# A change to a kernel

A Trainium2 kernel in Tile. Each change is traced through the code before it is run; then its result is given, and at the end why.

## The kernel

This version passes the check below.

~~~python
from contextlib import ExitStack
import concourse.bass as bass
import concourse.tile as tile
from concourse import mybir
from concourse.bass import ts
from concourse.masks import make_identity
from concourse._compat import with_exitstack
F32 = mybir.dt.float32
F32R = mybir.dt.float32r
BF16 = mybir.dt.bfloat16
I32 = mybir.dt.int32
AF = mybir.ActivationFunctionType
ALU = mybir.AluOpType
AX = mybir.AxisListType
PSUM = bass.MemoryType.PSUM
P = 128
EPS = 1e-5
NEG = -1e30
HD = 8
HB = 32
SHIFT = 96
EB = 256
@with_exitstack
def attn_moe_kernel(
    ctx: ExitStack,
    tc: tile.TileContext,
    x: bass.AP,
    wq: bass.AP,
    wk: bass.AP,
    wv: bass.AP,
    wo: bass.AP,
    b_out: bass.AP,
    wr: bass.AP,
    shared: bass.AP,
    routed: bass.AP,
    rope: bass.AP,
    out: bass.AP,
):
    nc = tc.nc
    B, T, D = x.shape
    KC = D // P
    TT = T // P
    NT = B * TT
    NH = D // HD
    NSEL = routed.shape[0] // P
    WR = routed.shape[1]
    I = WR // 3 // KC
    IC = I // P
    WS = shared.shape[1]
    IS = WS // 3 // KC
    ISC = IS // P
    G = 4
    NKV = NH // G
    NK = NKV * HD
    NC = NKV // G
    J = 3
    NS = -(-NKV // J)
    KR = SHIFT + 2 * J
    QSCALE = HD**-0.5
    FT = 4
    NTOK = NT * P
    ET = EB // P
    RW = 4
    NBLK = (2 * NTOK - NSEL) // EB + NSEL
    const = ctx.enter_context(tc.tile_pool(name="const", bufs=1))
    keep = ctx.enter_context(tc.tile_pool(name="keep", bufs=1))
    dram = ctx.enter_context(
        tc.tile_pool(name="dram", bufs=1, space=bass.MemoryType.DRAM)
    )
    small = ctx.enter_context(tc.tile_pool(name="small", bufs=4))
    shared_pool = ctx.enter_context(tc.tile_pool(name="shared", bufs=1))
    ps_mm = ctx.enter_context(tc.tile_pool(name="ps_mm", bufs=5, space=PSUM))
    ps_tp = ctx.enter_context(tc.tile_pool(name="ps_tp", bufs=2, space=PSUM))
    ps_av = ctx.enter_context(tc.tile_pool(name="ps_av", bufs=1, space=PSUM))
    early = ExitStack()
    aconst = early.enter_context(tc.tile_pool(name="aconst", bufs=1))
    work = early.enter_context(tc.tile_pool(name="work", bufs=2))
    xs = keep.tile([P, NT, D], F32, name="xs")
    records = keep.tile([P, NT, 2, RW], I32, name="records")
    rows = dram.tile([NTOK, D], F32, name="rows")
    slots = dram.tile([NSEL * NTOK, RW], I32, name="slots")
    results = dram.tile([2 * NTOK + P, D], F32, name="results")
    shared_out = dram.tile([NTOK, D], F32, name="shared_out")
    ident = const.tile([P, P], F32, name="ident")
    make_identity(nc, ident)
    def load_x(b):
        nc.sync.dma_start(
            out=xs[:, ts(b, TT), :], in_=x[b].rearrange("(t p) d -> p t d", p=P)
        )
    load_x(0)
    wqkv = aconst.tile([P, KC, D + 2 * NK], F32, name="wqkv")
    for w, lo, n in ((wq, 0, D), (wk, D, NK), (wv, D + NK, NK)):
        nc.scalar.dma_start(
            out=wqkv[:, :, lo : lo + n], in_=w.rearrange("(k p) n -> p k n", p=P)
        )
    ropes = aconst.tile([P, 2, TT, HD], F32, name="ropes")
    nc.scalar.dma_start(out=ropes, in_=rope)
    for b in range(1, B):
        load_x(b)
    wo_sb = aconst.tile([P, KC, D], F32, name="wo_sb")
    nc.scalar.dma_start(out=wo_sb, in_=wo.rearrange("(k p) n -> p k n", p=P))
    bias = aconst.tile([P, D], F32, name="bias")
    nc.scalar.dma_start(out=bias, in_=b_out.partition_broadcast(P))
    wr_sb = const.tile([P, KC, NSEL], F32, name="wr_sb")
    nc.scalar.dma_start(out=wr_sb, in_=wr)
    mask = aconst.tile([P, P], BF16, name="mask")
    nc.gpsimd.memset(mask, 0.0)
    nc.gpsimd.affine_select(
        out=mask,
        in_=mask,
        pattern=[[-1, P]],
        compare_op=ALU.is_ge,
        fill=NEG,
        base=0,
        channel_multiplier=1,
    )
    ident_b = aconst.tile([P, P], BF16, name="ident_b")
    nc.vector.tensor_copy(ident_b, ident)
    ident_r = aconst.tile([P, P], F32R, name="ident_r")
    nc.vector.tensor_copy(ident_r, ident)
    order = const.tile([P, NSEL], F32, name="order")
    for e in range(NSEL):
        nc.gpsimd.memset(order[:, e : e + 1], float(NSEL - e))
    ones = const.tile([P, P], BF16, name="ones")
    before = const.tile([P, P], BF16, name="before")
    nc.gpsimd.memset(ones, 1.0)
    nc.gpsimd.affine_select(
        out=before,
        in_=ones,
        pattern=[[1, P]],
        compare_op=ALU.is_gt,
        fill=0.0,
        base=0,
        channel_multiplier=-1,
    )
    upto = const.tile([P, NSEL, NSEL], F32, name="upto")
    nc.gpsimd.memset(upto, 1.0)
    nc.gpsimd.affine_select(
        out=upto,
        in_=upto,
        pattern=[[1, NSEL], [-1, NSEL]],
        compare_op=ALU.is_ge,
        fill=0.0,
        base=0,
        channel_multiplier=0,
    )
    def counter(name, n, step, by_partition=0):
        i = const.tile([P, n], I32, name=f"{name}_i")
        nc.gpsimd.iota(i, pattern=[[step, n]], base=0, channel_multiplier=by_partition)
        f = const.tile([P, n], F32, name=name)
        nc.vector.tensor_copy(f, i)
        return f
    region0 = counter("region0", NSEL, NTOK)
    fills = counter("fills", NTOK // EB, EB)
    blocks = counter("blocks", NBLK, 1)
    cum = const.tile([P, NT + 1, NSEL], BF16, name="cum")
    nc.vector.memset(cum[:, 0, :], 0.0)
    place1 = aconst.tile([P, J, 1], F32, name="place1")
    nc.gpsimd.memset(place1[SHIFT:P], 1.0)
    for sign, base in ((1, 0), (-1, 1)):
        nc.gpsimd.affine_select(
            out=place1[SHIFT:P],
            in_=place1[SHIFT:P],
            pattern=[[-2 * sign, J], [0, 1]],
            compare_op=ALU.is_ge,
            fill=0.0,
            base=base,
            channel_multiplier=sign,
        )
    qAs, ksts, v_aug = [], [], []
    for i in range(3):
        t = aconst.tile([P, NS * G, T], F32R, name=f"qA_{i}")
        nc.vector.memset(t[:, (NS - 1) * G :, :].bitcast(F32), 0.0)
        qAs.append(t)
        t = aconst.tile([P, NKV, T], F32R, name=f"kst_{i}")
        nc.vector.memset(t[0:SHIFT].bitcast(F32), 0.0)
        for k0 in range(0, NKV, J):
            n = min(J, NKV - k0)
            nc.scalar.copy(
                t[SHIFT:P, k0 : k0 + n, :], place1[SHIFT:P, 0:n, :].to_broadcast([P - SHIFT, n, T])
            )
        ksts.append(t)
    for i in range(3 * TT):
        t = aconst.tile([P, NKV, 32], F32, name=f"v_aug{i}")
        nc.gpsimd.memset(t, 0.0)
        nc.gpsimd.memset(t[:, :, HD : HD + 1], 1.0)
        v_aug.append(t)
    half = const.tile([P, FT], F32, name="half")
    nc.gpsimd.memset(half, -0.5)
    ws_sb = const.tile([P, WS], F32, name="ws_sb")
    per = NSEL * NTOK // P
    unused = aconst.tile([P, per, RW], I32, name="unused")
    nc.gpsimd.memset(unused, 0)
    nc.gpsimd.iota(
        unused[:, :, 1], pattern=[[0, per]], base=2 * NTOK, channel_multiplier=1
    )
    nc.gpsimd.memset(records, 0)
    nc.gpsimd.iota(
        records[:, :, :, 0], pattern=[[P, NT], [0, 2]], base=0, channel_multiplier=1
    )
    nc.gpsimd.iota(
        records[:, :, :, 1], pattern=[[2, NT], [1, 2]], base=0, channel_multiplier=2 * NT
    )
    def moments(mv, i, src):
        st = small.tile([P, 6], F32, tag="st", name="st")
        nc.vector.bn_stats(st, src)
        nc.vector.bn_aggr(mv[:, i, :], st)
    def rstd(mv, n):
        r = small.tile([P, n], F32, tag=f"rstd{n}", name="r")
        nc.gpsimd.tensor_scalar(r, mv[:, :, 1], EPS, None, ALU.add)
        nc.gpsimd.tensor_tensor(r, r, half[:, 0:n], ALU.pow)
        return r
    def normed(dst, src, mv, r, i):
        nc.vector.tensor_scalar(
            dst, src, mv[:, i, 0:1], r[:, i : i + 1], ALU.subtract, ALU.mult
        )
    timeline = []
    def at(when, step, *args):
        timeline.append((when, len(timeline), step, args))
    held = {}
    def clear_slots():
        nc.scalar.dma_start(out=slots.rearrange("(p r) c -> p r c", p=P), in_=unused)
    def load_shared():
        nc.scalar.dma_start(out=ws_sb, in_=shared)
    def norm1(b):
        mv = small.tile([P, TT, 2], F32, tag="mv1", name=f"mv1_{b}", bufs=2)
        for tt in range(TT):
            moments(mv, tt, xs[:, b * TT + tt, :])
        r = rstd(mv, TT)
        for tt in range(TT):
            xn = work.tile([P, D], F32, tag="xn", name=f"xn{b}_{tt}")
            normed(xn, xs[:, b * TT + tt, :], mv, r, tt)
            held["xn", b, tt] = xn
    def transposed(b, tt):
        xn = held.pop(("xn", b, tt))
        pt = ps_tp.tile([P, KC, P], F32, tag="tp", name=f"pxn{b}_{tt}")
        for k in range(KC):
            nc.tensor.transpose(pt[:, k, :], xn[:, ts(k, P)], ident)
        xnT = work.tile([P, KC, P], F32, tag="xnT", name=f"xnT{b}_{tt}", bufs=1)
        nc.scalar.copy(xnT, pt)
        held["xnT", b, tt] = xnT
    NHK = (D + NK) // HD
    H2 = HD // 2
    def project(b, tt):
        xnT = held.pop(("xnT", b, tt))
        pq = ps_tp.tile([P, D + 2 * NK], F32, tag="tp", name=f"pq{b}_{tt}")
        for k in range(KC):
            nc.tensor.matmul(
                pq,
                lhsT=xnT[:, k, :],
                rhs=wqkv[:, k, :],
                start=(k == 0),
                stop=(k == KC - 1),
            )
        nc.scalar.copy(
            v_aug[b % 3 * TT + tt][:, :, 0:HD],
            pq[:, D + NK :].rearrange("p (h d) -> p h d", d=HD),
        )
        heads = pq[:, 0 : D + NK].rearrange("p (h d) -> p h d", d=HD)
        ra = work.tile([P, NHK, HD], F32, tag="ra", name=f"ra{b}_{tt}", bufs=1)
        rb = work.tile([P, NHK, HD], F32, tag="rb", name=f"rb{b}_{tt}", bufs=1)
        cos, sin = ropes[:, 0, tt, :], ropes[:, 1, tt, :]
        nc.vector.tensor_tensor(
            ra, heads, cos.unsqueeze(1).to_broadcast([P, NHK, HD]), ALU.mult
        )
        for to, of in ((0, H2), (H2, 0)):
            nc.vector.tensor_tensor(
                rb[:, :, to : to + H2],
                heads[:, :, of : of + H2],
                sin[:, to : to + H2].unsqueeze(1).to_broadcast([P, NHK, H2]),
                ALU.mult,
            )
        full = work.tile([P, NHK, HD], F32, tag="full", name=f"full{b}_{tt}")
        nc.gpsimd.tensor_tensor(full, ra, rb, ALU.add)
        qs = work.tile([P, NS * G, J * HB], F32R, tag="qs", name=f"qs{b}_{tt}", bufs=1)
        ks = work.tile([P, NKV * HB], F32R, tag="ks", name=f"ks{b}_{tt}")
        held["qs", b, tt] = full, qs, ks
    def split(b, tt, i):
        full, qs, ks = held["qs", b, tt]
        if i == 0:
            to = ks.rearrange("p (h b a d) -> p h b a d", b=2, a=2, d=HD)
            of = full[:, NH:, :].unsqueeze(2).to_broadcast([P, NKV, 2, HD])
            pairs = [(to[:, :, :, 0, :], to[:, :, :, 1, :], of)]
        else:
            c, b2 = divmod(i - 1, 2)
            n = heads_in(c)
            to = qs[:, ts(c, G), 0 : n * HB].rearrange(
                "p g (j a b d) -> p j g a b d", a=2, b=2, d=HD
            )
            of = full[:, c * J * G : (c * J + n) * G, :].rearrange(
                "p (j g) d -> p j g d", g=G
            )
            pairs = [(to[:, :, :, 0, b2, :], to[:, :, :, 1, b2, :], of)]
        for low, high, of in pairs:
            nc.gpsimd.tensor_copy(high, of)
            nc.gpsimd.tensor_tensor(low, of, high, ALU.subtract)
    def heads_in(c):
        return min(J, NKV - c * J)
    def keysT(b, tt):
        ks = held["qs", b, tt][2]
        if tt == 0:
            held["kA", b] = work.tile(
                [SHIFT, NS, T], F32R, tag="kA", name=f"kA{b}", bufs=1
            )
        kA = held["kA", b]
        pt = ps_tp.tile([P, NS, P], F32, tag="tp", name=f"pkT{b}_{tt}")
        for c in range(NS):
            n = heads_in(c) * HB
            nc.tensor.matmul(
                pt[0:n, c, :],
                lhsT=ks[:, c * SHIFT : c * SHIFT + n],
                rhs=ident_r,
                start=True,
                stop=True,
            )
        whole = NKV // J
        nc.vector.tensor_copy(kA[:, 0:whole, ts(tt, P)], pt[0:SHIFT, 0:whole, :])
        if whole < NS:
            nc.vector.tensor_copy(kA[0:n, whole, ts(tt, P)], pt[0:n, whole, :])
    def keys_apart(b):
        kA, kst = held.pop(("kA", b)), ksts[b % 3]
        for j in range(J):
            n = len(range(j, NKV, J))
            part = slice(HB * j, HB * j + HB)
            nc.sync.dma_start(
                out=kst[part, j:NKV:J, :].bitcast(F32), in_=kA[part, 0:n, :].bitcast(F32)
            )
    def queriesT(b, tt, c):
        qs = held["qs", b, tt][1]
        n = heads_in(c) * HB
        pt = ps_tp.tile([P, G, P], F32, tag="tp", name=f"pqT{b}_{tt}_{c}")
        for g in range(G):
            nc.tensor.matmul(
                pt[0:n, g, :],
                lhsT=qs[:, c * G + g, 0:n],
                rhs=ident_r,
                start=True,
                stop=True,
            )
        nc.scalar.copy(qAs[b % 3][0:n, ts(c, G), ts(tt, P)], pt[0:n])
    def maxima_of(b, tt):
        width = (tt + 1) * P
        for c in range(NS):
            per = min(512 // width, heads_in(c))
            for k0 in range(0, heads_in(c), per):
                nk = min(per, heads_in(c) - k0)
                ng = 512 // (nk * width)
                for g0 in range(0, G, ng):
                    yield c, c * J + k0, nk, g0, ng
    def maxima(b, tt, c, k0, nk, g0, ng):
        qA, kst = qAs[b % 3], ksts[b % 3]
        if ("nmx", b, tt) not in held:
            held["nmx", b, tt] = small.tile(
                [P, NKV, G], F32, tag="nmx", name=f"nmx{b}_{tt}", bufs=2
            )
        nmx = held["nmx", b, tt]
        width = (tt + 1) * P
        sc = ps_mm.tile([P, ng, nk, width], F32, tag="mm", name="sc")
        for g in range(ng):
            nc.tensor.matmul(
                sc[:, g, :, :],
                lhsT=qA[0:SHIFT, c * G + g0 + g, ts(tt, P)],
                rhs=kst[0:SHIFT, k0 : k0 + nk, 0:width],
                start=True,
                stop=False,
            )
            nc.tensor.matmul(
                sc[:, g, :, width - P :],
                lhsT=ident_b,
                rhs=mask.unsqueeze(1).to_broadcast([P, nk, P]),
                start=False,
                stop=True,
            )
        nc.vector.tensor_reduce(
            nmx[:, k0 : k0 + nk, g0 : g0 + ng].rearrange("p k g -> p g k"),
            sc,
            AX.X,
            ALU.max,
            negate=True,
        )
    def split_shift(b, tt):
        nmx = held.pop(("nmx", b, tt))
        nhl = small.tile([P, NKV, 2, G], F32R, tag="nhl", name=f"nhl{b}_{tt}", bufs=2)
        nc.vector.tensor_copy(nhl[:, :, 1, :], nmx)
        nc.vector.tensor_tensor(nhl[:, :, 0, :], nmx, nhl[:, :, 1, :], ALU.subtract)
        held["nhl", b, tt] = nhl
    def shiftT(b, tt):
        nhl = held.pop(("nhl", b, tt))
        pm = ps_tp.tile([2 * NH, P], F32, tag="tp", name=f"pm{b}_{tt}")
        nc.tensor.matmul(
            pm,
            lhsT=nhl.rearrange("p k a g -> p (k a g)"),
            rhs=ident_r,
            start=True,
            stop=True,
        )
        nm = work.tile([2 * NH, P], F32R, tag="nm", name=f"nm{b}_{tt}")
        nc.vector.tensor_copy(nm, pm)
        for c in range(NS):
            n = 2 * heads_in(c)
            lo = c * J * 2 * G
            nc.sync.dma_start(
                out=qAs[b % 3][SHIFT : SHIFT + n, ts(c, G), ts(tt, P)].bitcast(F32),
                in_=nm[lo : lo + n * G, :].bitcast(F32),
            )
    def weights_of(b, kv, s, t):
        sc = ps_mm.tile([P, G, P], F32, tag="mm", name="scT")
        nc.tensor.matmul(
            sc,
            lhsT=ksts[b % 3][0:KR, kv, ts(s, P)],
            rhs=qAs[b % 3][0:KR, ts(kv // J, G), ts(t, P)],
            start=True,
            stop=True,
        )
        e = work.tile([P, G, P], F32, tag="ex", name="ex", bufs=EX)
        nc.scalar.activation(e, sc, AF.Exp, scale=QSCALE)
        if s == t:
            nc.gpsimd.affine_select(
                out=e,
                in_=e,
                pattern=[[0, G], [1, P]],
                compare_op=ALU.is_ge,
                fill=0.0,
                base=0,
                channel_multiplier=-1,
            )
        held["ex", b, kv, s, t] = e
    def values(b, c, s, t):
        if s == 0:
            held["av", b, c, t] = ps_av.tile([P, 512], F32, tag="av", name=f"av{b}_{c}_{t}")
        av = held["av", b, c, t]
        for j in range(G):
            e = held.pop(("ex", b, c * G + j, s, t))
            nc.tensor.matmul(
                av[32 * j : 32 * j + 32, :],
                lhsT=v_aug[b % 3 * TT + s][:, c * G + j, :],
                rhs=e.rearrange("p g t -> p (g t)"),
                start=(s == 0),
                stop=(s == t),
            )
        if s == t:
            avs = work.tile([P, 512], F32, tag="avs", name="avs")
            nc.vector.tensor_copy(avs, held.pop(("av", b, c, t)))
            held["avs", b, c, t] = avs
    def softmaxed(b, c, t):
        avs = held.pop(("avs", b, c, t))
        if c == 0:
            held["cx", b, t] = work.tile([P, D], F32, tag="cx", name=f"cx{b}_{t}", bufs=4)
        cx = held["cx", b, t]
        pt = ps_tp.tile([P, G, G, 32], F32, tag="tp", name="pav")
        for g in range(G):
            nc.tensor.transpose(
                pt[:, g, :, :].rearrange("p j r -> p (j r)"), avs[:, ts(g, P)], ident
            )
        rs = small.tile([P, G, G], F32, tag="rs", name="rs")
        nc.vector.reciprocal(
            rs, pt[:, :, :, HD : HD + 1].rearrange("p g j x -> p g (j x)")
        )
        nc.vector.tensor_tensor(
            cx[:, ts(c, P)].rearrange("p (j g d) -> p g j d", j=G, g=G),
            pt[:, :, :, 0:HD],
            rs.unsqueeze(3).to_broadcast([P, G, G, HD]),
            ALU.mult,
        )
    def contextT(b, t):
        cx = held.pop(("cx", b, t))
        pt = ps_tp.tile([P, KC, P], F32, tag="tp", name=f"pcx{b}_{t}")
        for k in range(KC):
            nc.tensor.transpose(pt[:, k, :], cx[:, ts(k, P)], ident)
        cxT = work.tile([P, KC, P], F32, tag="cxT", name=f"cxT{b}_{t}")
        nc.scalar.copy(cxT, pt)
        held["cxT", b, t] = cxT
    def projected(b, t):
        cxT = held.pop(("cxT", b, t))
        py = ps_tp.tile([P, D], F32, tag="tp", name=f"py{b}_{t}")
        for k in range(KC):
            nc.tensor.matmul(
                py,
                lhsT=cxT[:, k, :],
                rhs=wo_sb[:, k, :],
                start=(k == 0),
                stop=(k == KC - 1),
            )
        if t == 0:
            held["y", b] = (
                work.tile([P, TT, D], F32, tag="y", name=f"y{b}", bufs=1),
                small.tile([P, TT, 2], F32, tag="mvy", name=f"mvy{b}", bufs=2),
            )
        y, mvy = held["y", b]
        nc.vector.tensor_tensor(y[:, t, :], py, bias, ALU.add)
        moments(mvy, t, y[:, t, :])
    def norm_y(g):
        y, mvy = held["y", g]
        r = rstd(mvy, TT)
        for i in range(TT):
            normed(y[:, i, :], y[:, i, :], mvy, r, i)
    def residual(g, i):
        y, n = held["y", g][0], g * TT + i
        nc.gpsimd.tensor_tensor(xs[:, n, :], xs[:, n, :], y[:, i, :], ALU.add)
    def norm2(g):
        del held["y", g]
        mv2 = small.tile([P, TT, 2], F32, tag="mv2", name=f"mv2_{g}", bufs=2)
        for i in range(TT):
            moments(mv2, i, xs[:, g * TT + i, :])
        r = rstd(mv2, TT)
        xn = shared_pool.tile([P, TT, D], F32, tag="x2n", name=f"x2n{g}")
        for i in range(TT):
            normed(xn[:, i, :], xs[:, g * TT + i, :], mv2, r, i)
        held["x2n", g] = xn
        nc.sync.dma_start(
            out=rows[g * T : (g + 1) * T, :].rearrange("(t p) d -> p t d", p=P), in_=xn
        )
    def tokensT(g, i):
        if i == 0:
            held["x2T", g] = shared_pool.tile(
                [P, KC, T], F32, tag="x2T", name=f"x2T{g}", bufs=3
            )
        pt = ps_tp.tile([P, KC, P], F32, tag="tp", name=f"px2{g}_{i}")
        for k in range(KC):
            nc.tensor.transpose(pt[:, k, :], held["x2n", g][:, i, ts(k, P)], ident)
        nc.scalar.copy(held["x2T", g][:, :, ts(i, P)], pt)
    def sel(name, n=NSEL):
        return small.tile([P, TT, n] if n else [P, TT], F32, tag=name, name=name, bufs=2)
    def wide(a):
        return a.unsqueeze(2).to_broadcast([P, TT, NSEL])
    def logits(g):
        pl = ps_tp.tile([P, TT, NSEL], F32, tag="tp", name=f"pl{g}")
        for i in range(TT):
            for k in range(KC):
                nc.tensor.matmul(
                    pl[:, i, :],
                    lhsT=held["x2T", g][:, k, ts(i, P)],
                    rhs=wr_sb[:, k, :],
                    start=(k == 0),
                    stop=(k == KC - 1),
                )
        s = sel("s")
        nc.scalar.activation(s, pl, AF.Exp, scale=-1.0)
        held["s", g] = s
    def best(s, k):
        m, eq, pr, hot = sel(f"m{k}", 0), sel("eq"), sel("pr", 0), sel(f"hot{k}")
        nc.vector.tensor_reduce(m, s, AX.X, ALU.max)
        nc.vector.tensor_tensor(eq, s, wide(m), ALU.is_equal)
        nc.vector.tensor_tensor(
            eq, eq, order.unsqueeze(1).to_broadcast([P, TT, NSEL]), ALU.mult
        )
        nc.vector.tensor_reduce(pr, eq, AX.X, ALU.max)
        nc.vector.tensor_tensor(hot, eq, wide(pr), ALU.is_equal)
        return m, hot
    def choose(g):
        s = held.pop(("s", g))
        nc.vector.tensor_scalar_add(s, s, 1.0)
        nc.vector.reciprocal(s, s)
        m1, hot1 = best(s, 1)
        nc.vector.scalar_tensor_tensor(s, hot1, -2.0, s, ALU.mult, ALU.add)
        m2, hot2 = best(s, 2)
        chosen = small.tile([P, TT, NSEL], BF16, tag="chosen", name="chosen", bufs=2)
        nc.vector.tensor_tensor(chosen, hot1, hot2, ALU.add)
        for i in range(TT):
            n = g * TT + i
            nc.vector.tensor_tensor(
                cum[:, n + 1, :], cum[:, n, :], chosen[:, i, :], ALU.add
            )
        held["hot", g] = hot1, hot2, chosen
        den = sel("den", 0)
        nc.vector.tensor_tensor(den, m1, m2, ALU.add)
        nc.vector.reciprocal(den, den)
        for k, m in enumerate((m1, m2)):
            weight = sel(f"weight{k}", 0)
            nc.vector.tensor_tensor(weight, m, den, ALU.mult)
            held["weight", g, k] = weight
    def places(g):
        hot1, hot2, chosen = held.pop(("hot", g))
        place = ps_tp.tile([P, TT, NSEL], F32, tag="tp", name=f"place{g}")
        for i in range(TT):
            n = g * TT + i
            nc.tensor.matmul(
                place[:, i, :], lhsT=before, rhs=chosen[:, i, :], start=True, stop=False
            )
            nc.tensor.matmul(
                place[:, i, :], lhsT=ones, rhs=cum[:, n, :], start=False, stop=True
            )
        row = sel("row")
        nc.vector.tensor_tensor(
            row, place, region0.unsqueeze(1).to_broadcast([P, TT, NSEL]), ALU.add
        )
        for k, hot in enumerate((hot1, hot2)):
            to_row = sel("to_row")
            nc.vector.tensor_tensor(to_row, hot, row, ALU.mult)
            to = small.tile([P, TT], I32, tag=f"to{k}", name=f"to{k}", bufs=2)
            row_of = sel("row_of", 0)
            nc.vector.tensor_reduce(row_of, to_row, AX.X, ALU.add)
            nc.vector.tensor_copy(to, row_of)
            held["to", g, k] = to
    def scatter(g, i):
        n = g * TT + i
        for k in range(2):
            record = records[:, n, k, :]
            nc.gpsimd.tensor_copy(
                record[:, 2:3].bitcast(F32), held["weight", g, k][:, i : i + 1]
            )
            put = nc.gpsimd.indirect_dma_start(
                out=slots,
                out_offset=bass.IndirectOffsetOnAxis(
                    ap=held["to", g, k][:, i : i + 1], axis=0
                ),
                in_=record,
                in_offset=None,
            )
            tc.declare_no_dep(put.ins, group="slots", reason="slots differ")
            tc.add_to_no_dep_group("slots", put.ins)
    def parts(w, ic):
        n = ic * P * KC
        gate, up = (
            w[:, lo : lo + n].rearrange("p (k i) -> p k i", k=KC) for lo in (0, n)
        )
        return gate, up, w[:, 2 * n :].rearrange("p (i d) -> p i d", d=D)
    def gate_up(w, ic, i, xT):
        gate, up, _ = parts(w, ic)
        gu = ps_mm.tile([P, 2, EB], F32, tag="mm", name="gu")
        for half, m in enumerate((gate, up)):
            for k in range(KC):
                nc.tensor.matmul(
                    gu[:, half, :],
                    lhsT=m[:, k, ts(i, P)],
                    rhs=xT[:, k, :],
                    start=(k == 0),
                    stop=(k == KC - 1),
                )
        return gu
    def down(w, ic, act, t):
        po = ps_mm.tile([P, D], F32, tag="mm", name="po")
        d = parts(w, ic)[2]
        for k in range(ic):
            nc.tensor.matmul(
                po,
                lhsT=act[:, k, ts(t, P)],
                rhs=d[:, k, :],
                start=(k == 0),
                stop=(k == ic - 1),
            )
        return po
    def shared_gate_up(b, i):
        if i == 0:
            held["act", b] = shared_pool.tile([P, ISC, T], F32, tag="sact", name=f"sact{b}")
        x2T = held["x2T", b]
        gu = gate_up(ws_sb, ISC, i, x2T)
        th = shared_pool.tile([P, T], F32, tag="th", name="th", bufs=2)
        nc.scalar.activation(th, gu[:, 0, :], AF.Tanh, scale=0.5)
        nc.vector.scalar_tensor_tensor(th, th, 1.0, gu[:, 0, :], ALU.add, ALU.mult)
        nc.vector.scalar_tensor_tensor(
            held["act", b][:, i, :], th, 0.5, gu[:, 1, :], ALU.mult, ALU.mult
        )
    def shared_down(b, t):
        po = down(ws_sb, ISC, held["act", b], t)
        if b == B - 1:
            nc.vector.tensor_copy(acc[:, b * TT + t, :], po)
            return
        ya = shared_pool.tile([P, D], F32, tag="ya", name=f"ya{b}_{t}", bufs=2)
        nc.vector.tensor_copy(ya, po)
        by_tile = shared_out.rearrange("(p n) d -> p n d", n=NT)
        nc.sync.dma_start(out=by_tile[:, b * TT + t, :], in_=ya)
    def shared_back():
        n = (B - 1) * TT
        nc.scalar.dma_start(
            out=acc[:, 0:n, :],
            in_=shared_out.rearrange("(p n) d -> p n d", n=NT)[:, 0:n, :],
        )
    def block_table():
        pc = ps_tp.tile([P, NSEL], F32, tag="tp", name="pc")
        nc.tensor.matmul(pc, lhsT=ones, rhs=cum[:, NT, :], start=True, stop=True)
        FB = NTOK // EB
        more = const.tile([P, NSEL, FB], F32, name="more")
        nc.vector.tensor_tensor(
            more,
            pc.unsqueeze(2).to_broadcast([P, NSEL, FB]),
            fills.unsqueeze(1).to_broadcast([P, NSEL, FB]),
            ALU.is_gt,
        )
        nb = const.tile([P, NSEL], F32, name="nb")
        nc.vector.tensor_reduce(nb, more, AX.X, ALU.add)
        nbs = nb.unsqueeze(1).to_broadcast([P, NSEL, NSEL])
        run = const.tile([P, NSEL, NSEL], F32, name="run")
        nc.vector.tensor_tensor(run, upto, nbs, ALU.mult)
        end = const.tile([P, NSEL], F32, name="end")
        nc.vector.tensor_reduce(end, run, AX.X, ALU.add)
        final = const.tile([P, 1], F32, name="final")
        nc.vector.tensor_scalar_add(final, end[:, NSEL - 1 : NSEL], -1.0)
        block = const.tile([P, NBLK], F32, name="block")
        nc.vector.tensor_scalar(block, blocks, final, None, ALU.min)
        shape = [P, NBLK, NSEL]
        def by_expert(a):
            return a.unsqueeze(1).to_broadcast(shape)
        def by_block(a):
            return a.unsqueeze(2).to_broadcast(shape)
        def summed(name, a):
            t = const.tile([P, NBLK], F32, name=name)
            nc.vector.tensor_reduce(t, a, AX.X, ALU.add)
            return t
        past = const.tile(shape, F32, name="past")
        nc.vector.tensor_tensor(past, by_expert(end), by_block(block), ALU.is_le)
        expert = summed("expert", past)
        which = const.tile([P, NBLK], I32, name="which")
        nc.vector.tensor_copy(which, expert)
        nc.vector.tensor_tensor(past, past, by_expert(nb), ALU.mult)
        start = summed("start", past)
        nc.vector.tensor_tensor(start, block, start, ALU.subtract)
        nc.vector.tensor_scalar_mul(start, start, float(EB))
        first = const.tile([P, NBLK], I32, name="first")
        nc.vector.scalar_tensor_tensor(
            first, expert, float(NTOK), start, ALU.mult, ALU.add
        )
        return which, first
    def gathered(dst, src, idx):
        nc.gpsimd.indirect_dma_start(
            out=dst,
            out_offset=None,
            in_=src,
            in_offset=bass.IndirectOffsetOnAxis(ap=idx, axis=0),
        )
    def number(engine, a, b, most):
        return engine.value_load(a[0:1, b : b + 1], min_val=0, max_val=most)
    def fetch_weights(b):
        held["w", b] = wpool.tile([P, 1, WR], F32, tag="w", name=f"w{b}")
        e = number(nc.sync, which, b, NSEL - 1)
        nc.sync.dma_start(
            out=held["w", b],
            in_=routed.rearrange("(e p) w -> p e w", p=P)[:, bass.ds(e, 1), :],
        )
    def fetch_records(b):
        held["of", b] = ffn.tile([P, ET, RW], I32, tag="of", name=f"of{b}", bufs=6)
        s = number(nc.gpsimd, first, b, NSEL * NTOK - EB)
        nc.gpsimd.dma_start(
            out=held["of", b],
            in_=slots[bass.ds(s, EB), :].rearrange("(p t) c -> p t c", t=ET),
        )
    def fetch_rows(b):
        held["xg", b] = [
            ffn.tile([P, D], F32, tag="xg", name=f"xg{b}_{t}", bufs=4 * ET)
            for t in range(ET)
        ]
        for t in range(ET):
            gathered(held["xg", b][t], rows, held["of", b][:, t, 0:1])
    def block_gate_up(w, xg, b):
        pt = ps_tp.tile([P, KC, EB], F32, tag="tp", name=f"pxg{b}")
        for t in range(ET):
            for k in range(KC):
                nc.tensor.transpose(pt[:, k, ts(t, P)], xg[t][:, ts(k, P)], ident)
        xgT = ffn.tile([P, KC, EB], F32, tag="xgT", name=f"xgT{b}")
        nc.scalar.copy(xgT, pt)
        act = ffn.tile([P, IC, EB], F32, tag="act", name=f"act{b}")
        for i in range(IC):
            gu = gate_up(w, IC, i, xgT)
            sg = ffn.tile([P, EB], F32, tag="sg", name="sg", bufs=3)
            nc.scalar.activation(sg, gu[:, 0, :], AF.Silu)
            nc.vector.tensor_tensor(act[:, i, :], sg, gu[:, 1, :], ALU.mult)
        return act
    def block_down(w, b, act):
        of = held.pop(("of", b))
        for t in range(ET):
            po = down(w, IC, act, t)
            y = ffn.tile([P, D], F32, tag="yb", name=f"yb{b}_{t}", bufs=4)
            nc.vector.tensor_scalar(y, po, of[:, t, 2:3].bitcast(F32), None, ALU.mult)
            nc.gpsimd.indirect_dma_start(
                out=results,
                out_offset=bass.IndirectOffsetOnAxis(ap=of[:, t, 1:2], axis=0),
                in_=y,
                in_offset=None,
            )
    def fetch_results(g):
        held["ye", g] = ffn.tile([P, FT, 2, D], F32, tag="ye", name=f"ye{g}", bufs=4)
        nc.sync.dma_start(
            out=held["ye", g],
            in_=results[0 : 2 * NTOK, :].rearrange("(p n k) d -> p n k d", n=NT, k=2)[
                :, ts(g, FT), :, :
            ],
        )
    def finish(g, tiles):
        some = slice(tiles[0], tiles[-1] + 1)
        y0, y1 = (held["ye", g][:, some, k, :] for k in range(2))
        lo, n = g * FT + tiles[0], len(tiles)
        a = acc[:, lo : lo + n, :]
        nc.gpsimd.tensor_tensor(y0, y0, y1, ALU.add)
        nc.vector.tensor_tensor(a, a, y0, ALU.add)
        mv3 = small.tile([P, n, 2], F32, tag="mv3", name=f"mv3_{g}", bufs=2)
        for j in range(n):
            moments(mv3, j, a[:, j, :])
        r = rstd(mv3, n)
        mr = small.tile([P, n], F32, tag="mr", name="mr", bufs=2)
        nc.vector.scalar_tensor_tensor(mr, mv3[:, :, 0], -1.0, r, ALU.mult, ALU.mult)
        for j in range(n):
            nc.scalar.activation(
                a[:, j, :], a[:, j, :], AF.Identity, scale=r[:, j : j + 1], bias=mr[:, j : j + 1]
            )
        nc.vector.tensor_tensor(a, a, xs[:, lo : lo + n, :], ALU.add)
        nc.sync.dma_start(
            out=out.rearrange("b (t p) d -> p (b t) d", p=P)[:, lo : lo + n, :], in_=a
        )
    EX = 9
    at(-0.9, clear_slots)
    at(-0.5, load_shared)
    for b in range(B):
        at(b - 1.98, norm1, b)
        for tt in range(TT):
            a = b - 1.95 + 0.45 * tt
            at(a, transposed, b, tt)
            at(a + 0.05, project, b, tt)
            for i in range(1 + 2 * NS):
                at(a + 0.09 + 0.03 * i, split, b, tt, i)
            at(a + 0.16, keysT, b, tt)
            for c in range(NS):
                at(a + 0.22 + 0.06 * c, queriesT, b, tt, c)
        at(b - 1.3, keys_apart, b)
        when = b - 0.98
        for tt in range(TT):
            for m in maxima_of(b, tt):
                at(when, maxima, b, tt, *m)
                when += 0.032
            at(when + 0.001, split_shift, b, tt)
            at(when + 0.03, shiftT, b, tt)
        unit = 0.98 / (NC * 3 * G)
        when = b
        for c in range(NC):
            for t in range(TT):
                for s in range(t + 1):
                    for j in range(G):
                        at(when, weights_of, b, c * G + j, s, t)
                        when += unit
                    at(when + 0.05, values, b, c, s, t)
                at(when + 0.1, softmaxed, b, c, t)
                if c == NC - 1:
                    at(when + 0.15, contextT, b, t)
                    at(when + 0.19, projected, b, t)
        last = b == B - 1
        a = b + (1.175 if last else 1.22)
        at(a, norm_y, b)
        for t in range(TT):
            at(a + 0.02 + 0.01 * t, residual, b, t)
        at(a + 0.07, norm2, b)
        for t in range(TT):
            at(a + 0.12 + 0.02 * t, tokensT, b, t)
        at(a + 0.16, logits, b)
        at(a + 0.2, choose, b)
        at(a + 0.26, places, b)
        for t in range(TT):
            at(a + 0.28 + 0.03 * t, scatter, b, t)
    spans = {b: (b + 1.45, b + 2.45) for b in range(B - 4)}
    spans[B - 4] = B - 2.55, B - 1.4
    spans[B - 3] = B - 1.4, B - 0.1
    spans[B - 2] = B, B + 0.8
    for b, (a, z) in spans.items():
        step = (z - a) / (ISC + 2 * TT)
        for i in range(ISC):
            at(a + step * i, shared_gate_up, b, i)
        for t in range(TT):
            at(a + step * (ISC + 2 * t), shared_down, b, t)
    def free_early():
        nonlocal acc, wpool, ffn
        early.close()
        late = ctx.enter_context(tc.tile_pool(name="late", bufs=1))
        acc = late.tile([P, NT, D], F32, name="acc")
        wpool = ctx.enter_context(tc.tile_pool(name="wpool", bufs=3))
        ffn = ctx.enter_context(tc.tile_pool(name="ffn", bufs=2))
    def make_table():
        nonlocal which, first
        which, first = block_table()
    acc = wpool = ffn = which = first = None
    AHEAD = 2
    at(B + 0.26, free_early)
    at(B + 0.44, make_table)
    at(B + 0.5, fetch_weights, 0)
    at(B + 0.51, fetch_weights, 1)
    for b in range(AHEAD + 1):
        at(B + 0.56 + 0.01 * b, fetch_records, b)
    for b in range(AHEAD):
        at(B + 0.6 + 0.01 * b, fetch_rows, b)
    with tc.manual_schedule():
        for _, _, step, args in sorted(timeline, key=lambda e: e[:2]):
            step(*args)
    pending = None
    for b in range(NBLK):
        if b + AHEAD + 1 < NBLK:
            fetch_records(b + AHEAD + 1)
        if b + AHEAD < NBLK:
            fetch_weights(b + AHEAD)
            fetch_rows(b + AHEAD)
        w = held.pop(("w", b))[:, 0, :]
        act = block_gate_up(w, held["xg", b], b)
        if pending is not None:
            block_down(*pending)
        pending = (w, b, act)
        if b == NBLK // 2:
            shared_back()
    block_down(*pending)
    for i in range(ISC):
        shared_gate_up(B - 1, i)
    for t in range(TT):
        shared_down(B - 1, t)
    NF = NT // FT
    for g in range(NF - 1):
        fetch_results(g)
        finish(g, range(FT))
    fetch_results(NF - 1)
    finish(NF - 1, range(FT - TT))
    finish(NF - 1, range(FT - TT, FT))
def _rope_constants(np, T, dim, theta=10000.0):
    f = np.float32
    inv = (f(1.0) / np.power(f(theta), np.arange(0, dim, 2, dtype=f) / f(dim))).astype(f)
    freqs = np.outer(np.arange(T, dtype=f), inv).astype(f)
    cos, sin = np.cos(freqs), np.sin(freqs)
    both = np.stack([np.concatenate([cos, cos], 1), np.concatenate([-sin, sin], 1)])
    return np.ascontiguousarray(
        both.reshape(2, T // 128, 128, dim).transpose(2, 0, 1, 3).astype(f)
    )
def kernel(**inputs):
    import numpy as np
    import concourse.bacc as bacc
    from concourse.bass_utils import run_bass_kernel_spmd as run
    def given(name):
        return np.asarray(inputs["L0_" + name])
    def rows_inner(w):
        u, o, i = w.shape
        return np.ascontiguousarray(w.reshape(u, o, i // 128, 128).transpose(0, 3, 2, 1))
    x = given("attn_x")
    D = x.shape[2]
    arrays = {"x": x}
    for name in ("Wq", "Wk", "Wv", "Wo", "b_out"):
        arrays[name] = given("attn_" + name)
    arrays["w_router"] = rows_inner(given("ffn_w_router")[None])[0]
    def laid_out(w):
        return rows_inner(w).transpose(1, 0, 2, 3).reshape(128, w.shape[0], -1)
    sg, su, sd = (given("ffn_" + name) for name in ("sg", "su", "sd"))
    one = [w.reshape(1, -1, D) for w in (sg, su)] + [sd.transpose(1, 0, 2).reshape(1, D, -1)]
    arrays["shared"] = np.concatenate([laid_out(w)[:, 0] for w in one], 1)
    three = [laid_out(given("ffn_" + name)) for name in ("wg", "wu", "wd")]
    arrays["routed"] = np.concatenate(three, 2).transpose(1, 0, 2).reshape(-1, three[0].shape[2] * 3)
    arrays["rope"] = _rope_constants(np, x.shape[1], HD)
    nc = bacc.Bacc("TRN2", target_bir_lowering=False, num_devices=1)
    fed, args = {}, []
    for name, a in arrays.items():
        a = np.ascontiguousarray(a)
        fed[f"in_{name}"] = a
        args.append(
            nc.dram_tensor(
                f"in_{name}", a.shape, mybir.dt.from_np(a.dtype), kind="ExternalInput"
            ).ap()
        )
    args.append(nc.dram_tensor("out_0", x.shape, F32, kind="ExternalOutput").ap())
    with tile.TileContext(nc) as tc:
        attn_moe_kernel(tc, *args)
    return run(nc, [fed], core_ids=[0]).results[0]["out_0"]
~~~

## The check

Each version is built for the chip and then run in the instruction-level simulator with its race detector on. The run must end, and the outputs must be finite and agree with the reference within bounds. A version can fail by a data race, a semaphore race, a deadlock, NaN or inf, wrong values, a read of memory that it has not written, or a refusal by the build. The simulator fills memory that was never written with NaN and refuses most reads of bytes that still belong to an earlier tile. Tile gives a tile its slot at its first write; tiles of one tag take their slots in the order in which the code first writes them, while other ready work may be reordered; a deadlock over slots is found when the kernel is built.

## Change 1, to the kernel above

~~~diff
--- before.py
+++ after.py
@@ -62,6 +62,7 @@
     ET = EB // P
     RW = 4
     NBLK = (2 * NTOK - NSEL) // EB + NSEL
+    NMOST = NBLK - NSEL // 2
     const = ctx.enter_context(tc.tile_pool(name="const", bufs=1))
     keep = ctx.enter_context(tc.tile_pool(name="keep", bufs=1))
     dram = ctx.enter_context(
@@ -710,7 +711,9 @@
         nc.vector.scalar_tensor_tensor(
             first, expert, float(NTOK), start, ALU.mult, ALU.add
         )
-        return which, first
+        used = const.tile([P, 1], I32, name="used")
+        nc.vector.tensor_copy(used, end[:, NSEL - 1 : NSEL])
+        return which, first, used
     def gathered(dst, src, idx):
         nc.gpsimd.indirect_dma_start(
             out=dst,
@@ -720,23 +723,23 @@
         )
     def number(engine, a, b, most):
         return engine.value_load(a[0:1, b : b + 1], min_val=0, max_val=most)
-    def fetch_weights(b):
-        held["w", b] = wpool.tile([P, 1, WR], F32, tag="w", name=f"w{b}")
+    def fetch_weights(b, kind="", bufs=3):
+        held["w", b] = wpool.tile([P, 1, WR], F32, tag=f"w{kind}", name=f"w{b}", bufs=bufs)
         e = number(nc.sync, which, b, NSEL - 1)
         nc.sync.dma_start(
             out=held["w", b],
             in_=routed.rearrange("(e p) w -> p e w", p=P)[:, bass.ds(e, 1), :],
         )
-    def fetch_records(b):
-        held["of", b] = ffn.tile([P, ET, RW], I32, tag="of", name=f"of{b}", bufs=6)
+    def fetch_records(b, kind="", bufs=6):
+        held["of", b] = ffn.tile([P, ET, RW], I32, tag=f"of{kind}", name=f"of{b}", bufs=bufs)
         s = number(nc.gpsimd, first, b, NSEL * NTOK - EB)
         nc.gpsimd.dma_start(
             out=held["of", b],
             in_=slots[bass.ds(s, EB), :].rearrange("(p t) c -> p t c", t=ET),
         )
-    def fetch_rows(b):
+    def fetch_rows(b, kind="", bufs=4):
         held["xg", b] = [
-            ffn.tile([P, D], F32, tag="xg", name=f"xg{b}_{t}", bufs=4 * ET)
+            ffn.tile([P, D], F32, tag=f"xg{kind}", name=f"xg{b}_{t}", bufs=bufs * ET)
             for t in range(ET)
         ]
         for t in range(ET):
@@ -768,7 +771,8 @@
                 in_offset=None,
             )
     def fetch_results(g):
-        held["ye", g] = ffn.tile([P, FT, 2, D], F32, tag="ye", name=f"ye{g}", bufs=4)
+        kind, bufs = ("_rest", 1) if g == NF - 1 else ("", 3)
+        held["ye", g] = wpool.tile([P, FT, 2, D], F32, tag=f"w{kind}", name=f"ye{g}", bufs=bufs)
         nc.sync.dma_start(
             out=held["ye", g],
             in_=results[0 : 2 * NTOK, :].rearrange("(p n k) d -> p n k d", n=NT, k=2)[
@@ -862,9 +866,9 @@
         wpool = ctx.enter_context(tc.tile_pool(name="wpool", bufs=3))
         ffn = ctx.enter_context(tc.tile_pool(name="ffn", bufs=2))
     def make_table():
-        nonlocal which, first
-        which, first = block_table()
-    acc = wpool = ffn = which = first = None
+        nonlocal which, first, used
+        which, first, used = block_table()
+    acc = wpool = ffn = which = first = used = None
     AHEAD = 2
     at(B + 0.26, free_early)
     at(B + 0.44, make_table)
@@ -877,19 +881,32 @@
     with tc.manual_schedule():
         for _, _, step, args in sorted(timeline, key=lambda e: e[:2]):
             step(*args)
+    def rest_of_blocks(b, used):
+        if b == NBLK:
+            return
+        with tc.If(used > b):
+            fetch_records(b, "_rest", 1)
+            fetch_weights(b, "_rest", 1)
+            fetch_rows(b, "_rest", 1)
+            w = held.pop(("w", b))[:, 0, :]
+            block_down(w, b, block_gate_up(w, held.pop(("xg", b)), b))
+            rest_of_blocks(b + 1, used)
+    rest_of_blocks(
+        NMOST, nc.values_load(used[0:1, 0:1], min_val=0, max_val=NBLK)
+    )
     pending = None
-    for b in range(NBLK):
-        if b + AHEAD + 1 < NBLK:
+    for b in range(NMOST):
+        if b + AHEAD + 1 < NMOST:
             fetch_records(b + AHEAD + 1)
-        if b + AHEAD < NBLK:
+        if b + AHEAD < NMOST:
             fetch_weights(b + AHEAD)
             fetch_rows(b + AHEAD)
         w = held.pop(("w", b))[:, 0, :]
-        act = block_gate_up(w, held["xg", b], b)
+        act = block_gate_up(w, held.pop(("xg", b)), b)
         if pending is not None:
             block_down(*pending)
         pending = (w, b, act)
-        if b == NBLK // 2:
+        if b == NMOST // 2:
             shared_back()
     block_down(*pending)
     for i in range(ISC):
~~~

### Trace

1. The diff, hunk by hunk.
 - `NMOST = NBLK - NSEL // 2`: a new host-side count.
 - `block_table`: new tile `used` in `const`, [P, 1] I32, copied from `end[:, NSEL - 1 : NSEL]`, and returned third.
 - `fetch_weights`, `fetch_records`, `fetch_rows`: new `kind` and `bufs`; tags `w`, `of`, `xg` as before, or `w_rest`, `of_rest`, `xg_rest`.
 - `fetch_results`: `ye` moves from `ffn` (tag `ye`, 4 slots) to `wpool`, tag `w` (3) or `w_rest` (1).
 - `make_table` and the `None` line: `used` added.
 - `rest_of_blocks`: nested `tc.If` blocks for b from NMOST to NBLK-1, emitted before the main loop.
 - Main loop: NBLK becomes NMOST in the range, the prefetch limits and the `shared_back` trigger; `held["xg", b]` becomes a pop.

2. Sizes. `pq` is [P, D + 2*NK] in one bank with NK = D/4, so D = 256 fits (384 fp32) and KC = 2. `gate_up` takes x2T of width T into halves of EB = 256, so T = 256 and TT = 2. B and NSEL are not printed. Four `ye` slots for NF groups suggest NF = 4, NT = 16, NTOK = 2048. For a worked case take NSEL = 8: NBLK = 4088 // 256 + 8 = 23 and NMOST = 19. These last values are an example, not a proof.

3. May a block be skipped? `nb` counts fills f*256 strictly below each expert's count, which is ceil(count/256). `upto` makes `end` a running sum, so `end[NSEL-1]` is the number of real blocks U. Earlier, blocks at or past U were clamped by `block = min(blocks, final)` to U-1, so they only recomputed the last block and wrote the same result rows. For U = 20, block 19 runs in the first If (20 > 19), and the test for 20 fails. For U = 23 the nest reaches b = 22, then `if b == NBLK: return`. For U = 16 the main loop still runs 16, 17 and 18 as repeats of block 15. Every real block runs once or more. Closed.

4. Can U exceed `max_val=NBLK`? The counts sum to 2*NTOK, and sum ceil(c/256) is at most (2*NTOK - NSEL)/256 + NSEL, floored: 23 in the example. `min_val=0` also holds. No bound is broken.

5. Who writes `used` before its read? `nc.vector.tensor_copy(used, end[...])` converts a small whole number in fp32 to I32, which is exact. `end` is written by the reduce above it. The table is made at B + 0.44 in the timeline, and `values_load` stands after the `with tc.manual_schedule()` block, so Python has rebound the name by then. `nonlocal which, first, used` has its binding in the `None` line. The parameter `used` of `rest_of_blocks` shadows the tile with the loaded value, and `used > b` compares that value. `nc.values_load` must give a value that all engines can branch on; its body is not printed, so nothing is charged to it. Partition 0 alone is read; since `pc` is a product with all-ones weights, every partition holds the same sum.

6. Prefetch counts. The timeline fetches records 0, 1, 2, weights 0, 1 and rows 0, 1. Main trip 0 fetches records 3, weights 2, rows 2. Trip 16: 19 < 19 is false, so no records, while weights 18 and rows 18 are fetched, with records 18 fetched in trip 15. Trips 17 and 18 fetch nothing. Every pop of ("w", b), ("xg", b) and ("of", b) finds its entry, and each is popped once: `block_down` pops `of`, and `xg` is read only by `block_gate_up`. `shared_back` fires at 9, inside the range.

7. Slots inside the If. When it begins, weights 0 and 1 hold two `w` slots, rows 0 and 1 four `xg` slots, records 0 to 2 three `of` slots. Could the nest wait on them? It uses the `_rest` tags, so no. It shares `xgT`, `act` (2 slots each), `sg` (3), `yb` (4), and PSUM `tp` and `mm`; no open tile of the main loop holds any of these, because its first `block_gate_up` comes later. The final batch's shared expert is deferred and holds only `x2T` at this point. The shared work of batch B-2 ends before B + 0.8 inside the manual order.
 Block 20 reuses the single `w_rest`, `of_rest` and both `xg_rest` slots. Its writes stand after `block_down` of block 19 in the same outer body, so all readers of block 19 precede the inner If. There is no software pipelining in the nest and no cycle.

8. Are bytes left stale in the not-taken case? No tile first written in an If body is read outside it: `act`, `w`, `of` and `xg` all finish in the body. The only surviving product is `results` in DRAM. Its rows for block 19 are needed only when U > 19, which is exactly when the body runs. `acc` is untouched there.

9. DRAM ordering. The Trainium skill on DMA (05) says that two DMAs on one queue are not ordered by it and that a completion wait is what orders them. Records in the nest read `slots`, which the clear and the scatters write. The no-dependency group covers only the scatters among themselves; the reader is not in it. The nest's indirect writes to `results` carry no such exemption, and neither do `fetch_results`' reads, so tracked dependencies remain across the If. Padding rows point past 2*NTOK, inside the P spare rows.

10. `ye` in `wpool`. Tag `w` now holds [P, 1, WR] and [P, 4, 2, 256] fp32, the latter 8,192 bytes a partition; a tag takes the larger size. With `bufs=3` on both and 1 on both `_rest` forms, the counts agree. Groups 0, 1 and 2 of `ye` follow weights 16, 17 and 18, whose last reader is the final `block_down`; the results need that same `block_down`, so there is no cycle. Group 3 takes `w_rest` after the nest. If NF were larger, slots would simply be reused after `finish`, since group g's finish is emitted before the next fetch.

11. Space. Old: 3W + 4*8192. New: 4*max(W, 8192) plus 2048 for `xg_rest` and a small `of_rest`. For W = 6144 that is 51,200 down to 34,816 plus padding; for W = 12,288 it is 69,632 down to 51,200. The example sizes shrink.

12. Operand legality. The nest calls the same helpers with the same engines: PSUM is read by `nc.scalar` and `nc.vector` only, GpSimd touches SBUF and DRAM. `used` is I32 in SBUF written by Vector. `bass.ds(e, 1)` and `bass.ds(s, EB)` are loaded inside the body, on the queue that issues the DMA, with the old bounds.

13. Weighing. No fault was found. The riskiest new access is the `w_rest` slot, written in nested conditional bodies and later by `ye` of the last group. It closes on `block_down(w, b, ...)` standing before `rest_of_blocks(b + 1, used)`, with `fetch_results` after every block. The residual risk is the builder's handling of four nested Ifs with DMAs in flight across them, which the printed lines do not show. The forecast is a pass.

Verdict before the run: it passes the check (chance of passing: 80 in 100).

### Result

The version passed the check. It also gave the right result on a Trainium2 chip.

## Why change 1 passed

A near version deadlocked:

~~~text
DeadlockException: Deadlock detected!
Tile of19_5811 (needed by I-5810, BassTileConditionalBlock from kernel.py::886) is waiting for a slot of tag 'of' of pool 'ffn' (bufs=6); only 3 of that tag's slots are held (by of0_5718, of1_5729, of2_5754), but this control-flow block can't start until as many are free as its body uses.
If the tiles on a line above must be live at the same time, raise bufs= for their tag or give some of them another tag.
  line 965, in kernel: with tile.TileContext(nc) as tc:
~~~

From that version to this one:

~~~diff
--- before.py
+++ after.py
@@ -724,6 +724,6 @@
     def number(engine, a, b, most):
         return engine.value_load(a[0:1, b : b + 1], min_val=0, max_val=most)
-    def fetch_weights(b):
-        held["w", b] = wpool.tile([P, 1, WR], F32, tag="w", name=f"w{b}")
+    def fetch_weights(b, kind="", bufs=3):
+        held["w", b] = wpool.tile([P, 1, WR], F32, tag=f"w{kind}", name=f"w{b}", bufs=bufs)
         e = number(nc.sync, which, b, NSEL - 1)
         nc.sync.dma_start(
@@ -731,6 +731,6 @@
             in_=routed.rearrange("(e p) w -> p e w", p=P)[:, bass.ds(e, 1), :],
         )
-    def fetch_records(b):
-        held["of", b] = ffn.tile([P, ET, RW], I32, tag="of", name=f"of{b}", bufs=6)
+    def fetch_records(b, kind="", bufs=6):
+        held["of", b] = ffn.tile([P, ET, RW], I32, tag=f"of{kind}", name=f"of{b}", bufs=bufs)
         s = number(nc.gpsimd, first, b, NSEL * NTOK - EB)
         nc.gpsimd.dma_start(
@@ -738,7 +738,7 @@
             in_=slots[bass.ds(s, EB), :].rearrange("(p t) c -> p t c", t=ET),
         )
-    def fetch_rows(b):
+    def fetch_rows(b, kind="", bufs=4):
         held["xg", b] = [
-            ffn.tile([P, D], F32, tag="xg", name=f"xg{b}_{t}", bufs=4 * ET)
+            ffn.tile([P, D], F32, tag=f"xg{kind}", name=f"xg{b}_{t}", bufs=bufs * ET)
             for t in range(ET)
         ]
@@ -772,5 +772,6 @@
             )
     def fetch_results(g):
-        held["ye", g] = ffn.tile([P, FT, 2, D], F32, tag="ye", name=f"ye{g}", bufs=4)
+        kind, bufs = ("_rest", 1) if g == NF - 1 else ("", 3)
+        held["ye", g] = wpool.tile([P, FT, 2, D], F32, tag=f"w{kind}", name=f"ye{g}", bufs=bufs)
         nc.sync.dma_start(
             out=held["ye", g],
@@ -885,7 +886,7 @@
             return
         with tc.If(used > b):
-            fetch_records(b)
-            fetch_weights(b)
-            fetch_rows(b)
+            fetch_records(b, "_rest", 1)
+            fetch_weights(b, "_rest", 1)
+            fetch_rows(b, "_rest", 1)
             w = held.pop(("w", b))[:, 0, :]
             block_down(w, b, block_gate_up(w, held.pop(("xg", b)), b))
~~~

The riskiest place is the start of `with tc.If(used > b):`. By then the timeline has fetched records 0 to 2, weights 0 and 1, and rows 0 and 1. The main loop, which frees them, is emitted after the nest.

The message gives the deciding rule: a control-flow block "can't start until as many are free as its body uses". `of0`, `of1` and `of2` hold three of the six `of` slots, so three are free. `of19` confirms NMOST = 19. With the trace's NSEL = 8, the nest fetches records 19 to 22, which is four. The held tiles wait for main-loop trips behind the block, which is a cycle found at build, so no program exists.

By the same count, `w` (two of three held) and `xg` (four of eight held, with eight tiles in the nest) would likely be short too. The message names only `of`.

The passing version calls `fetch_records(b, "_rest", 1)` and its two siblings. Their tags have no holder when the block starts. Four record tiles share one `of_rest` slot and the build accepts this, so the need is likely capped at the tag's `bufs`. Successive blocks can reuse the slot because `block_down` precedes `rest_of_blocks(b + 1, used)`. The nest's other tags, such as `xgT`, `act` and `yb`, have no main-loop holder yet.

The trace in hindsight. Step 7 decided it: it counted two `w`, four `xg` and three `of` slots held before the nest, and closed the wait with the `_rest` tags. It did not state that a block needs its body's slots free before it starts; that comes from the message. One detail of step 10 is false: the final `block_down` reads only weights 18, while weights 16 and 17 are last read by the `block_down` calls in trips 17 and 18. Its finding of no cycle stands, since all three calls are emitted before `fetch_results`.

Step 2 guessed NSEL = 8 and NTOK = 2048; `of19` agrees with its NMOST of 15 + 8 - 4 = 19. Steps 5 and 9 rested on builder code left out, for `values_load` and the tracked dependencies. Step 13 put `w_rest` first, while the near version failed on `of`. The pass settles the doubt about nested Ifs for this build, and the chip run gave the right result.

To carry over. When a Tile conditional block is placed ahead of a loop whose tiles are already prefetched, count for each tag the slots held at the block's start against those its whole body, nested blocks included, uses. Tiles released only after the block must not leave it short.
